# A change to a kernel

A Trainium2 kernel in raw Bass. Each change is traced through the code before it is run; then its result is given, and at the end why.

## The inputs

The reference program's inputs, by name, type and shape:

~~~text
L0_attn_x: float32 [2, 1024, 128]
L0_attn_w_qkv: float32 [384, 128]
L0_attn_w_out: float32 [128, 128]
L0_attn_b_out: float32 [128]
L0_ffn_Wg: float32 [128, 8]
L0_ffn_w1: float32 [128, 512]
L0_ffn_w2: float32 [512, 128]
L1_attn_in_proj_w: float32 [512, 128]
L1_attn_in_proj_b: float32 [512]
L1_attn_conv_w: float32 [256, 1, 4]
L1_attn_conv_b: float32 [256]
L1_attn_x_proj_w: float32 [40, 256]
L1_attn_dt_proj_w: float32 [256, 8]
L1_attn_dt_proj_b: float32 [256]
L1_attn_A_log: float32 [256, 16]
L1_attn_D_param: float32 [256]
L1_attn_out_proj_w: float32 [128, 256]
L1_attn_out_proj_b: float32 [128]
L1_ffn_w_up: float32 [512, 128]
L1_ffn_w_down: float32 [128, 512]
~~~

## The kernel

This version passes the check below. Parts that the changes do not touch are left out, as marked.

~~~python
from contextlib import ExitStack
import concourse.bass as bass
from concourse import mybir
F32 = mybir.dt.float32
BF16 = mybir.dt.bfloat16
ALU = mybir.AluOpType
ACT = mybir.ActivationFunctionType
AX = mybir.AxisListType
P = 128
CH = 512
TPC = CH // P
LN_EPS = 1e-5
RMS_EPS = 1e-8
F32_EPS = 1.1920928955078125e-07
MASKED = -1.0e30
FREE = 2
def macaron_kernel(nc, x_in, w_qkvT, w_outT, b_out, Wg, w1, w2, in_wT, in_b, conv_w, conv_b,
                   xp_wT, dt_wT, dt_b, A_log, D_param, op_wT, op_b, upT, downT, out):
    B, L, D = x_in.shape
    T = B * L
    NT = T // P
    NC = T // CH
    TPB = L // P
    E = Wg.shape[1]
    DFF = w1.shape[1]
    KB = DFF // P
    H, HD, WIN = 16, 8, 64
    JG = 4
    HPG = H // JG
    DI = in_wT.shape[1] // 2
    HV = DI // P
    DC = conv_w.shape[1]
    NS = A_log.shape[1]
    RK = dt_wT.shape[0]
# ... lines 35 to 37 left out
    with ExitStack() as ctx:
        def sb(name, shape, dt=F32):
            return ctx.enter_context(nc.sbuf_tensor(name, shape, dt))
        def sem(name):
            return ctx.enter_context(nc.semaphore(name))
# ... lines 43 to 58 left out
        alog = sb("alog", [P, HV * NS])
        aneg = sb("aneg", [P, HV * NS])
# ... lines 61 to 65 left out
        ones = sb("ones", [P, P])
# ... lines 67 to 80 left out
        rr = sb("rr", [P, TPC])
        nscale = sb("nscale", [P, TPC])
        xn = sb("xn", [P, CH])
        xT = sb("xT", [P, CH])
        hT = sb("hT", [P, KB, CH])
        hsq = sb("hsq", [P, KB, CH])
        top = sb("top", [P, TPC, 8])
        topd = sb("topd", [P, TPC, 8])
        tope = sb("tope", [P, TPC, 8])
        gz = sb("gz", [P, 8, TPC])
        g12 = sb("g12", [P, TPC, 2])
        gn = sb("gn", [P, TPC, 2])
        gs = sb("gs", [P, TPC])
        aw = sb("aw", [P, DFF])
        asum = sb("asum", [P, 2])
        thr = sb("thr", [P, 4])
# ... lines 97 to 124 left out
        bank = [ctx.enter_context(nc.psum_tensor(f"bank{i}", [P, 512], F32)) for i in range(4)]
        bk45 = ctx.enter_context(nc.psum_tensor("bk45", [P, 1024], F32))
        bk67 = ctx.enter_context(nc.psum_tensor("bk67", [P, 1024], F32))
        psT, psD = bk45[:, 0:512], bk45[:, 512:1024]
        psG, psQ = bk67[:, 0:512], bk67[:, 512:1024]
        w_in = sem("w_in")
        x_inp = sem("x_inp")
# ... lines 132 to 136 left out
        set_pe = sem("set_pe")
        set_act = sem("set_act")
        set_dve = sem("set_dve")
        set_dve_step = sem("set_dve_step")
        out_done = sem("out_done")
        def layer_norm_semaphores(name, ternary=False):
            return {
                "stats": sem(name + "_stats"),
# ... lines 145 to 149 left out
                "xpose": sem(name + "_xpose"),
            }
        class Ffn:
            def __init__(self, name, ternary, w_up, w_down, func):
                self.ternary, self.w_up, self.w_down, self.func = ternary, w_up, w_down, func
                self.ln = layer_norm_semaphores(name, ternary)
                self.xn, self.xpose = self.ln["xn"], self.ln["xpose"]
                self.xT = sem(name + "_xT")
                self.up = sem(name + "_up")
                self.h = sem(name + "_h")
                self.gstep = sem(name + "_gstep")
                self.down = sem(name + "_down")
                self.xupd = sem(name + "_xupd")
                if ternary:
                    self.hsq = sem(name + "_hsq")
                    self.ssq = sem(name + "_ssq")
                    self.gsum = sem(name + "_gsum")
                    self.rms = sem(name + "_rms")
                else:
                    self.logit = sem(name + "_logit")
                    self.topd = sem(name + "_topd")
                    self.tope = sem(name + "_tope")
                    self.scale = sem(name + "_scale")
        moe0 = Ffn("moe0", False, w1s, w2s, ACT.Relu)
        moe1 = Ffn("moe1", False, w1s, w2s, ACT.Relu)
        ter0 = Ffn("ter0", True, wup, wdn, ACT.Gelu)
        ter1 = Ffn("ter1", True, wup, wdn, ACT.Gelu)
        at = {k: sem("at_" + k) for k in (
            "xw", "xsh", "qkv", "qk", "v", "s", "max", "nmax", "exp",
            "rden", "p", "pt", "pts", "pvg", "pv", "cx", "op", "xupd", "ksh")} | layer_norm_semaphores("at")
        m1 = {k: sem("m1_" + k) for k in (
            "xT", "proj", "xb", "cstep", "conv", "u", "g")} | layer_norm_semaphores("m1")
        m2 = {k: sem("m2_" + k) for k in (
            "xp", "s3step", "r3", "xd", "dt", "ea", "eb", "ln", "dstep", "delta",
# ... lines 184 to 188 left out
        def xs(tok0, n):
            return x[:, bass.ds(tok0, n)]
        carried = [0]
        def carry_wait_vector():
            carried[0] += 1
            nc.vector.tensor_copy(carrier[:, carried[0]:carried[0] + 1], half[:, 0:1])
        def stepper(eng, s, base):
            count = [0]
            def link(ins):
                count[0] += 1
                ins.then_inc(s, 1)
                eng.wait_ge(s, base + count[0])
            return link
        LN_DVE = {False: 1, True: 4}
        def ln_stats(dve, r, idx, tok0, nt, ternary):
            link = stepper(dve, r["ln_step"], idx * LN_DVE[ternary])
            for i in range(nt):
                last = nc.vector.bn_stats(stats[:, i, :], xs(tok0 + i * D, D))
            link(last)
            carry_wait_vector()
            for i in range(nt):
                last = nc.vector.bn_aggr(mv[:, i, :], stats[:, i, :])
            last.then_inc(r["stats"], 1)
        def ln_apply(dve, r, idx, tok0, nt, ternary):
            dve.wait_ge(r["rstd"], idx + 1)
            scale = powers[:, 0:nt]
            if ternary:
                link = stepper(dve, r["ln_step"], idx * LN_DVE[ternary] + 1)
                link(nc.vector.tensor_tensor(rr[:, 0:nt], powers[:, TPC:TPC + nt], powers[:, 0:nt], ALU.mult))
                carry_wait_vector()
                nc.vector.tensor_scalar(rr[:, 0:nt], rr[:, 0:nt], RMS_EPS, None, ALU.add).then_inc(r["ln_step"], 1)
                dve.wait_ge(r["ln_step"], idx * LN_DVE[ternary] + 3)
                nc.vector.reciprocal(sd[:, 0:nt], rr[:, 0:nt]).then_inc(r["ln_step"], 1)
                dve.wait_ge(r["ln_step"], idx * LN_DVE[ternary] + 4)
                scale = nscale[:, 0:nt]
                nc.vector.tensor_tensor(scale, powers[:, 0:nt], sd[:, 0:nt], ALU.mult).then_inc(r["nscale"], 1)
                dve.wait_ge(r["nscale"], idx + 1)
            if not isinstance(idx, int) or idx > 0:
                dve.wait_ge(r["xpose"], idx)
            for i in range(nt):
                last = nc.vector.tensor_scalar(xn[:, i * D:(i + 1) * D], xs(tok0 + i * D, D), mv[:, i, 0:1],
                                               scale[:, i:i + 1], ALU.subtract, ALU.mult)
            last.then_inc(r["xn"], 1)
        def ln_pool(pool, r, idx, nt, ternary):
            pool.wait_ge(r["stats"], idx + 1)
            last = nc.gpsimd.tensor_tensor(veps[:, 0:nt], mv[:, 0:nt, 1], lneps[:, 0:nt], ALU.add)
            n = nt
            if ternary:
                last = nc.gpsimd.tensor_tensor(veps[:, TPC:2 * TPC], mv[:, :, 1], zeros[:, 0:TPC], ALU.add)
                n = 2 * TPC
            last.then_inc(r["veps"], 1)
            pool.wait_ge(r["veps"], idx + 1)
            nc.gpsimd.tensor_tensor(powers[:, 0:n], veps[:, 0:n], lnpow[:, 0:n], ALU.pow).then_inc(r["rstd"], 1)
        def ffn_vector(dve, f, before, count):
            dve.wait_ge(before, count)
            def gate(c):
                link = stepper(dve, f.gstep, c * 8)
                dve.wait_ge(f.logit, c + 1)
                carry_wait_vector()
                for i in range(TPC):
                    last = nc.vector.max(top[:, i, :], psG[:, i * 8:(i + 1) * 8])
                link(last)
                nc.vector.tensor_tensor(topd[:, :, :], top[:, :, :], top[:, :, 0:1].to_broadcast([P, TPC, 8]),
                                        ALU.subtract).then_inc(f.topd, 1)
                dve.wait_ge(f.tope, c + 1)
                link(nc.vector.tensor_reduce(gz[:, 0, :], tope[:, :, :], AX.X, ALU.add))
                link(nc.vector.reciprocal(gz[:, 1, :], gz[:, 0, :]))
                link(nc.vector.tensor_tensor(g12[:, :, :], tope[:, :, 0:2],
                                             gz[:, 1, :].rearrange("p (i o) -> p i o", o=1).to_broadcast([P, TPC, 2]),
                                             ALU.mult))
                link(nc.vector.tensor_tensor(gz[:, 2, :], g12[:, :, 0], g12[:, :, 1], ALU.add))
                link(nc.vector.tensor_scalar(gz[:, 3, :], gz[:, 2, :], F32_EPS, 2.0, ALU.max, ALU.mult))
                link(nc.vector.reciprocal(gz[:, 4, :], gz[:, 3, :]))
                link(nc.vector.tensor_tensor(gn[:, :, :], g12[:, :, :],
                                             gz[:, 4, :].rearrange("p (i o) -> p i o", o=1).to_broadcast([P, TPC, 2]),
                                             ALU.mult))
                nc.vector.tensor_tensor(gs[:, :], gn[:, :, 0], gn[:, :, 1], ALU.add).then_inc(f.scale, 1)
            def rms(c):
                link = stepper(dve, f.gstep, c * 2)
                dve.wait_ge(f.ssq, c + 1 + FREE)
                nc.vector.tensor_scalar(gz[:, 0, :], psG[:, 0:TPC], 1.0 / DFF, None, ALU.mult).then_inc(f.gsum, 1)
                dve.wait_ge(f.rms, c + 1)
                link(nc.vector.tensor_scalar(gz[:, 2, :], gz[:, 1, :], RMS_EPS, 2.0, ALU.add, ALU.mult))
                link(nc.vector.reciprocal(gs[:, :], gz[:, 2, :]))
            def update(c):
                dve.wait_ge(f.down, c + 1)
                if not f.ternary:
                    dve.wait_ge(f.scale, c + 1)
                for i in range(TPC):
                    at_ = c * CH + i * D
                    last = nc.vector.scalar_tensor_tensor(out=xs(at_, D), in0=psD[:, i * D:(i + 1) * D],
                                                          scalar=gs[:, i:i + 1], in1=xs(at_, D),
                                                          op0=ALU.mult, op1=ALU.add)
                last.then_inc(f.xupd, 1)
            side = rms if f.ternary else gate
            t_ = f.ternary
            ln_stats(dve, f.ln, 0, 0, TPC, t_)
            ln_apply(dve, f.ln, 0, 0, TPC, t_)
            ln_stats(dve, f.ln, 1, CH, TPC, t_)
            with dve.Fori(0, NC - 2) as c:
                ln_apply(dve, f.ln, c + 1, c * CH + CH, TPC, t_)
                ln_stats(dve, f.ln, c + 2, c * CH + 2 * CH, TPC, t_)
                side(c)
                update(c)
            ln_apply(dve, f.ln, NC - 1, (NC - 1) * CH, TPC, t_)
            for c in range(NC - 2, NC):
                side(c)
                update(c)
        def ffn_pool(pool, f):
            def squares(c):
                for k in range(KB):
                    pool.wait_ge(f.h, c * KB + k + 1)
                    if not isinstance(c, int) or c > 0:
                        pool.wait_ge(f.ssq, c + FREE)
                    nc.gpsimd.tensor_tensor(hsq[:, k, :], hT[:, k, :], hT[:, k, :], ALU.mult).then_inc(f.hsq, 1)
            def root(c):
                pool.wait_ge(f.gsum, c + 1)
                nc.gpsimd.tensor_tensor(gz[:, 1, :], gz[:, 0, :], half[:, 0:TPC], ALU.pow).then_inc(f.rms, 1)
            ln_pool(pool, f.ln, 0, TPC, f.ternary)
            ln_pool(pool, f.ln, 1, TPC, f.ternary)
            with pool.Fori(0, NC - 2) as c:
                if f.ternary:
                    squares(c)
                ln_pool(pool, f.ln, c + 2, TPC, f.ternary)
                if f.ternary:
                    root(c)
            if f.ternary:
                for c in range(NC - 2, NC):
                    squares(c)
                    root(c)
        def transposes(pe, xn_s, xpose_s, xT_s, idx):
            pe.wait_ge(xn_s, idx + 1)
            if not isinstance(idx, int) or idx > 0:
                pe.wait_ge(xT_s, idx)
            for i in range(TPC):
                last = nc.tensor.transpose(psT[:, i * P:(i + 1) * P], xn[:, i * P:(i + 1) * P], ident[:, :])
            last.then_inc(xpose_s, 1)
        def ffn_tensor(pe, f):
            def up(c):
                pe.wait_ge(f.xT, c + 1)
                if not f.ternary:
                    if not isinstance(c, int) or c > 0:
                        pe.wait_ge(f.topd, c + FREE)
                    for i in range(TPC):
                        last = nc.tensor.matmul(psG[:, i * 8:(i + 1) * 8], xT[:, i * P:(i + 1) * P], wg[:, :],
                                                start=True, stop=True)
                    last.then_inc(f.logit, 1)
                for k in range(KB):
                    nc.tensor.matmul(bank[k][:, :], f.w_up[:, k * P:(k + 1) * P], xT[:, :],
                                     start=True, stop=True).then_inc(f.up, 1)
            def down(c):
                if not isinstance(c, int) or c > 0:
                    pe.wait_ge(f.xupd, c + FREE)
                for k in range(KB):
                    pe.wait_ge(f.h, c * KB + k + 1)
                    for i in range(TPC):
                        last = nc.tensor.matmul(psD[:, i * P:(i + 1) * P], hT[:, k, i * P:(i + 1) * P],
                                                f.w_down[:, k, :], start=(k == 0 and i == 0), stop=(k == KB - 1),
                                                skip_group_check=True)
                last.then_inc(f.down, 1)
                if f.ternary:
                    for k in range(KB):
                        pe.wait_ge(f.hsq, c * KB + k + 1)
                        for i in range(TPC):
                            last = nc.tensor.matmul(psG[:, i:i + 1], hsq[:, k, i * P:(i + 1) * P], ones[:, 0:1],
                                                    start=(k == 0 and i == 0), stop=(k == KB - 1),
                                                    skip_group_check=True)
                    last.then_inc(f.ssq, 1)
            transposes(pe, f.xn, f.xpose, f.xT, 0)
            with pe.Fori(0, NC - 1) as c:
                up(c)
                transposes(pe, f.xn, f.xpose, f.xT, c + 1)
                down(c)
            up(NC - 1)
            down(NC - 1)
        def copy_xT(act, xpose_s, xT_s, used_s, used, idx):
            act.wait_ge(xpose_s, idx + 1)
            if not isinstance(idx, int) or idx > 0:
                act.wait_ge(used_s, used)
            nc.scalar.copy(xT[:, :], psT).then_inc(xT_s, 1)
        def ffn_scalar(act, f):
            def hidden(c):
                for k in range(KB):
                    act.wait_ge(f.up, c * KB + k + 1)
                    nc.scalar.activation(hT[:, k, :], bank[k][:, :], f.func).then_inc(f.h, 1)
            def gate(c):
                act.wait_ge(f.topd, c + 1 + FREE)
                nc.scalar.activation(tope[:, :, :], topd[:, :, :], ACT.Exp).then_inc(f.tope, 1)
            if f.ternary:
                nc.scalar.preload_act_table(f.func)
            copy_xT(act, f.xpose, f.xT, f.up, 0, 0)
            with act.Fori(0, NC - 1) as c:
                hidden(c)
                copy_xT(act, f.xpose, f.xT, f.up, (c + 1) * KB, c + 1)
                if not f.ternary:
                    gate(c)
            hidden(NC - 1)
            if not f.ternary:
                gate(NC - 1)
        def is_tile(t):
            return not isinstance(t, int) or 0 <= t < NT
        def after(t):
            return not isinstance(t, int) or t >= 0
        def over_tiles(eng, body):
            body(0, 0)
            body(1, 1)
            with eng.Fori(0, NT // 2 - 2) as pair:
                for q in range(2):
                    body(pair * 2 + 2 + q, q)
            for t in range(NT - 2, NT + 2):
                body(t, t % 2)
        psX, psP = psQ[:, 0:P], psQ[:, P:2 * P]
        def attn_vector(dve):
            dve.wait_ge(moe0.xupd, NC + FREE)
            def context(t):
                dve.wait_ge(at["pv"], t + 1)
                nc.vector.tensor_copy(cxT[:, :], psD).then_inc(at["cx"], 1)
            def maxima(t, j):
                heads = slice(j * HPG, (j + 1) * HPG)
                dve.wait_ge(at["s"], t * JG + j + 1)
                nc.vector.tensor_reduce(smax[:, heads], bank[j][:, :].rearrange("p (a k) -> p a k", a=HPG),
                                        AX.X, ALU.max).then_inc(at["max"], 1)
                dve.wait_ge(at["max"], t * JG + j + 1)
                nc.vector.tensor_scalar(nmax[:, heads], smax[:, heads], -1.0, None, ALU.mult).then_inc(at["nmax"], 1)
            def sums(t, j):
                heads = slice(j * HPG, (j + 1) * HPG)
                dve.wait_ge(at["exp"], t * JG + j + 1)
                nc.vector.reciprocal(rden[:, heads], den[:, heads]).then_inc(at["rden"], 1)
            def copy_qk(t):
                dve.wait_ge(at["qkv"], t + 1)
                if after(t - 1):
                    dve.wait_ge(at["s"], t * JG)
                    nc.vector.tensor_copy(kT[:, 0:64], kT[:, P:P + 64]).then_inc(at["ksh"], 1)
                for a in range(HPG):
                    nc.vector.tensor_scalar(qm[:, a, :], psQ[:, 0:P], qmask[:, a:a + 1], None, ALU.mult)
                if after(t - 1):
                    dve.wait_ge(at["ksh"], t)
                nc.vector.tensor_copy(kT[:, 64:64 + P], psQ[:, P:2 * P]).then_inc(at["qk"], 1)
            def copy_v(t, q):
                if after(t - 2):
                    dve.wait_ge(at["pv"], t - 1)
                nc.vector.tensor_copy(va[:, q, :, :, 0:HD], psQ[:, 2 * P:4 * P].rearrange(
                    "p (s h e) -> p s h e", s=2, e=HD)).then_inc(at["v"], 1)
            def update(t):
                dve.wait_ge(at["op"], t + 1)
                nc.vector.tensor_tensor(xs(t * D, D), psP, xs(t * D, D), ALU.add).then_inc(at["xupd"], 1)
            def body(t, q):
                if after(t - 2):
                    context(t - 2)
                if is_tile(t + 1):
                    ln_stats(dve, at, t + 1, t * D + D, 1, False)
                if is_tile(t):
                    maxima(t, 0)
                if is_tile(t + 1):
                    ln_apply(dve, at, t + 1, t * D + D, 1, False)
                if is_tile(t):
                    maxima(t, 1)
                    sums(t, 0)
                if after(t - 2):
                    update(t - 2)
                if is_tile(t):
                    maxima(t, 2)
                    sums(t, 1)
                    maxima(t, 3)
                if is_tile(t + 1):
                    copy_qk(t + 1)
                if is_tile(t):
                    sums(t, 2)
                    sums(t, 3)
                if is_tile(t + 1):
                    copy_v(t + 1, 1 - q)
            ln_stats(dve, at, 0, 0, 1, False)
            ln_apply(dve, at, 0, 0, 1, False)
            dve.wait_ge(set_attn, 1)
            copy_qk(0)
            copy_v(0, 0)
            over_tiles(dve, body)
        def attn_pool(pool):
            ln_pool(pool, at, 0, 1, False)
            def tile(t):
                if is_tile(t + 1):
                    ln_pool(pool, at, t + 1, 1, False)
                for j in range(JG):
                    probs = ssub[:, j, :].rearrange("p (a k) -> p a k", a=HPG)
                    r = rden[:, j * HPG:(j + 1) * HPG].rearrange("p (a o) -> p a o", o=1).to_broadcast([P, HPG, P])
                    pool.wait_ge(at["rden"], t * JG + j + 1)
                    nc.gpsimd.tensor_tensor(probs, probs, r, ALU.mult).then_inc(at["p"], 1)
            with pool.Fori(0, NT - 1) as t:
                tile(t)
            tile(NT - 1)
        def attn_tensor(pe):
            psPT = [psT, psG]
            def bank_free(t):
                if after(t - 1):
                    pe.wait_ge(at["qk"], t)
                    pe.wait_ge(at["v"], t)
            def xpose(t):
                pe.wait_ge(at["xn"], t + 1)
                if after(t - 3):
                    pe.wait_ge(at["xupd"], t - 2)
                bank_free(t)
                nc.tensor.transpose(psX, xn[:, 0:P], ident[:, :]).then_inc(at["xpose"], 1)
            def qkv(t):
                pe.wait_ge(at["xw"], t + 1)
# ... lines 493 to 527 left out
            def values(t, q, j):
# ... lines 529 to 541 left out
                else:
                    last.then_inc(at["pvg"], 1)
            def body(t, q):
                if is_tile(t - 1):
                    prob_t(t - 1, 0)
                    prob_t(t - 1, 1)
                if is_tile(t):
                    scores(t, 0)
                if after(t - 2):
                    project(t - 2)
                if is_tile(t - 1):
                    values(t - 1, 1 - q, 0)
                    prob_t(t - 1, 2)
                    values(t - 1, 1 - q, 1)
                    prob_t(t - 1, 3)
                if is_tile(t + 1):
                    xpose(t + 1)
                if is_tile(t):
                    scores(t, 2)
                if is_tile(t + 1):
                    qkv(t + 1)
                if is_tile(t - 1):
                    values(t - 1, 1 - q, 2)
                    values(t - 1, 1 - q, 3)
            def project(t):
                pe.wait_ge(at["cx"], t + 1)
                bank_free(min(t + 3, NT) if isinstance(t, int) else t + 3)
                for j in range(JG):
                    nc.tensor.matmul(psP, cxT[:, j * P:(j + 1) * P], wo[:, j, :], start=(j == 0), stop=False)
                nc.tensor.matmul(psP, ones[0:1, :], bo[0:1, :], start=False, stop=True).then_inc(at["op"], 1)
            xpose(0)
            qkv(0)
            over_tiles(pe, body)
        def attn_scalar(act):
            psPT = [psT, psG]
            def copy_x(t):
                if not isinstance(t, int) or t > 0:
                    act.wait_ge(at["qkv"], t)
                    nc.scalar.copy(xw[:, 0:64], xw[:, P:P + 64]).then_inc(at["xsh"], 1)
                    act.wait_ge(at["xsh"], t)
                act.wait_ge(at["xpose"], t + 1)
                nc.scalar.copy(xw[:, 64:64 + P], psX).then_inc(at["xw"], 1)
            def probs(t, j):
                act.wait_ge(at["nmax"], t * JG + j + 1)
                if after(t - 1):
                    act.wait_ge(at["pt"], t * JG - JG + j + 1)
                for a in range(HPG):
                    h = j * HPG + a
                    last = nc.scalar.activation(ssub[:, j, a * P:(a + 1) * P], bank[j][:, a * P:(a + 1) * P],
                                                ACT.Exp, bias=nmax[:, h:h + 1], accum_out=den[:, h:h + 1])
                last.then_inc(at["exp"], 1)
            def probs_t(t, j):
                act.wait_ge(at["pt"], t * JG + j + 1)
                if j >= 2:
                    act.wait_ge(at["pvg"], t * (JG - 1) + j - 1)
                elif not isinstance(t, int) or t > 0:
                    act.wait_ge(at["pv"], t)
                nc.scalar.copy(pT[:, j % 2, :], psPT[j % 2]).then_inc(at["pts"], 1)
            def body(t, q):
                before, here, behind = is_tile(t - 1), is_tile(t), is_tile(t + 1)
                if before:
                    probs_t(t - 1, 0)
                    probs_t(t - 1, 1)
                if here:
                    probs(t, 0)
                if before:
                    probs_t(t - 1, 2)
                if here:
                    probs(t, 1)
                if before:
                    probs_t(t - 1, 3)
                if behind:
                    copy_x(t + 1)
                if here:
                    probs(t, 2)
                if here:
                    probs(t, 3)
            copy_x(0)
            over_tiles(act, body)
        CPB = L // CH
        PROJ = 2 * HV
        def ssm1_vector(dve):
            dve.wait_ge(ter0.xupd, NC + FREE)
            def ln(c):
                ln_stats(dve, m1, c, c * CH, TPC, False)
                ln_apply(dve, m1, c, c * CH, TPC, False)
            def conv(c, r):
                link = stepper(dve, m1["cstep"], c * (DC - 1))
                dve.wait_ge(m1["xb"], (c + 1) * HV + FREE)
                if not isinstance(c, int) or c > 0:
                    dve.wait_ge(m1["u"], c + FREE)
                for k in range(DC):
                    for h in range(HV):
                        src = xb[:, r, h, k:k + CH]
                        if k == 0:
                            last = nc.vector.tensor_scalar(cacc[:, h, :], src, cw[:, h, k:k + 1], cb[:, h:h + 1],
                                                           ALU.mult, ALU.add)
                        else:
                            last = nc.vector.scalar_tensor_tensor(out=cacc[:, h, :], in0=src, scalar=cw[:, h, k:k + 1],
                                                                  in1=cacc[:, h, :], op0=ALU.mult, op1=ALU.add)
                    if k < DC - 1:
                        link(last)
                last.then_inc(m1["conv"], 1)
            ln(0)
            with dve.Fori(0, B - 1) as b:
                for r in range(CPB):
                    ln(b * CPB + r + 1)
                    conv(b * CPB + r, r)
            c0 = (B - 1) * CPB
            for r in range(CPB):
                if r < CPB - 1:
                    ln(c0 + r + 1)
                conv(c0 + r, r)
        def ssm1_pool(pool):
            with pool.Fori(0, NC) as c:
                ln_pool(pool, m1, c, TPC, False)
        def ssm1_tensor(pe):
            def proj(c):
                pe.wait_ge(m1["xT"], c + 1)
                if not isinstance(c, int) or c > 0:
                    pe.wait_ge(m1["xb"], c * HV + FREE)
                    pe.wait_ge(m1["g"], c + FREE)
                for k in range(PROJ):
                    nc.tensor.matmul(bank[k][:, :], win[:, k * P:(k + 1) * P], xT[:, :],
                                     start=True, stop=True).then_inc(m1["proj"], 1)
            transposes(pe, m1["xn"], m1["xpose"], m1["xT"], 0)
            with pe.Fori(0, NC - 1) as c:
                proj(c)
                transposes(pe, m1["xn"], m1["xpose"], m1["xT"], c + 1)
            proj(NC - 1)
        def ssm1_scalar(act):
            def chunk(c, r, last):
                if r > 0:
                    act.wait_ge(m1["xb"], c * HV + FREE)
                    for h in range(HV):
                        i = nc.scalar.copy(xb[:, r, h, 0:DC - 1], xb[:, r - 1, h, CH:CH + DC - 1])
                for h in range(HV):
                    act.wait_ge(m1["proj"], c * PROJ + h + 1)
                    nc.scalar.activation(xb[:, r, h, DC - 1:], bank[h][:, :], ACT.Identity,
                                         bias=bin_[:, h:h + 1]).then_inc(m1["xb"], 1)
                act.wait_ge(m1["proj"], (c + 1) * PROJ)
                for h in range(HV):
                    i = nc.scalar.activation(g[:, h, bass.ds(c * CH, CH)], bank[HV + h][:, :], ACT.Silu,
                                             bias=bin_[:, HV + h:HV + h + 1])
                i.then_inc(m1["g"], 1)
                if not last:
                    copy_xT(act, m1["xpose"], m1["xT"], m1["proj"], (c + 1) * PROJ, c + 1)
                act.wait_ge(m1["conv"], c + 1)
                for h in range(HV):
                    i = nc.scalar.activation(u[:, h, bass.ds(c * CH, CH)], cacc[:, h, :], ACT.Silu)
                i.then_inc(m1["u"], 1)
            nc.scalar.preload_act_table(ACT.Silu)
            copy_xT(act, m1["xpose"], m1["xT"], m1["proj"], 0, 0)
# ... lines 695 to 699 left out
        def ssm2_vector(dve):
            with dve.Fori(0, B) as b:
# ... lines 702 to 716 left out
                link(nc.vector.tensor_scalar(ea[:, :, :], eb[:, :, :], 1.0, -1.0, ALU.add, ALU.add))
                dve.wait_ge(m2["ln"], b + 1)
                link(nc.vector.tensor_tensor(delta[:, :, :], delta[:, :, :], du[:, :, :], ALU.add))
                link(nc.vector.tensor_tensor(eb[:, :, :], eb[:, :, :], ea[:, :, :], ALU.subtract))
                link(nc.vector.tensor_tensor(delta[:, :, :], delta[:, :, :], eb[:, :, :], ALU.add))
                nc.vector.tensor_tensor(du[:, :, :], delta[:, :, :], u[:, :, bass.ds(b * L, L)],
                                        ALU.mult).then_inc(m2["delta"], 1)
                dve.wait_ge(m2["delta"], b + 1)
                carry_wait_vector()
                with dve.Fori(0, NS // 2) as pair:
                    for q in range(2):
# ... lines 728 to 733 left out
                        for h in range(HV):
# ... lines 735 to 737 left out
                            nc.vector.tensor_tensor_scan(hst[q][:, h, :], dA[q][:, h, :], dBu[:, h, :], 0.0,
                                                         ALU.mult, ALU.add).then_inc(scanned[h], 1)
                for h in range(HV):
                    dve.wait_ge(reduced[h], (b + 1) * NS + FREE)
# ... lines 742 to 745 left out
                dve.wait_ge(m2["op"], b + 1)
                nc.vector.tensor_tensor(xs(b * L, L), bk45[:, :], xs(b * L, L), ALU.add).then_inc(m2["xupd"], 1)
        def ssm2_pool(pool):
            with pool.Fori(0, B) as b:
                with pool.Fori(0, NS // 2) as pair:
                    for q in range(2):
                        k = b * NS + pair * 2 + q
                        pool.wait_ge(m2["Cs"], k + 1 + FREE)
                        for h in range(HV):
                            pool.wait_ge(scanned[h], k + 1 + FREE)
                            pool.wait_ge(reduced[h], k + FREE)
                            nc.gpsimd.tensor_tensor(hC[:, h, :], hst[q][:, h, :], Cs[:, q, :], ALU.mult
                                                    ).then_inc(hC_done[h], 1)
        def ssm2_tensor(pe):
            pe.wait_ge(m1["u"], NC + FREE)
            with pe.Fori(0, B) as b:
                pe.wait_ge(m2["xupd"], b + FREE)
                for r in range(CPB):
                    for h in range(HV):
# ... lines 765 to 818 left out
        def ssm2_scalar(act):
            nc.scalar.preload_act_table_set("natural_log_exp_and_others")
            with act.Fori(0, B) as b:
# ... lines 822 to 830 left out
                act.wait_ge(m2["ea"], b + 1)
                nc.scalar.activation(eb[:, :, :], ea[:, :, :], ACT.Exp, scale=-1.0).then_inc(m2["eb"], 1)
                act.wait_ge(m2["eb"], b + 1)
                nc.scalar.activation(du[:, :, :], eb[:, :, :], ACT.Ln, bias=1.0).then_inc(m2["ln"], 1)
                act.wait_ge(m2["delta"], b + 1)
                with act.Fori(0, NS // 2) as pair:
                    for q in range(2):
                        n = pair * 2 + q
                        k = b * NS + n
                        for h in range(HV):
                            act.wait_ge(scanned[h], k - 1 + FREE)
                            nc.scalar.activation(dA[q][:, h, :], delta[:, h, :], ACT.Exp,
                                                 scale=aneg[:, bass.ds(n + h * NS, 1)]).then_inc(dA_done[h], 1)
                        act.wait_ge(m2["C"], k + 1)
                        for h in range(HV):
                            act.wait_ge(hC_done[h], k - 1 + FREE)
                        nc.scalar.copy(Cs[:, q, :], bk67[:, :]).then_inc(m2["Cs"], 1)
        def weights_vector(dve):
            dve.wait_ge(w_in, 16 * len(loads))
            link = stepper(dve, set_dve_step, 0)
            nc.vector.tensor_reduce(asum[:, 0:1], wup[:, :], AX.X, ALU.add, apply_absolute_value=True)
            link(nc.vector.tensor_reduce(asum[:, 1:2], wdn[:, :, :], AX.XY, ALU.add, apply_absolute_value=True))
            dve.wait_ge(set_act, 1)
            nc.vector.tensor_scalar(aneg[:, :], aneg[:, :], -1.0, None, ALU.mult)
            for h in range(HV):
                nc.vector.tensor_scalar(diagD[:, h, :], ident[:, :], dpar[:, h:h + 1], None, ALU.mult)
            dve.wait_ge(set_pe, 1)
            nc.vector.tensor_scalar(thr[:, 0:2], psG[:, 0:2], 0.5 / (DFF * D), None, ALU.mult)
            link(nc.vector.tensor_scalar(thr[:, 2:4], psG[:, 0:2], -0.5 / (DFF * D), None, ALU.mult))
            for i, w in enumerate((wup[:, :], wdn[:, :, :].rearrange("p k n -> p (k n)"))):
                link(nc.vector.tensor_scalar(aw[:, :], w, thr[:, i:i + 1], None, ALU.is_gt))
                link(nc.vector.scalar_tensor_tensor(out=w, in0=w, scalar=thr[:, 2 + i:3 + i], in1=aw[:, :],
                                                    op0=ALU.is_lt, op1=ALU.subtract))
                last = nc.vector.tensor_scalar(w, w, -1.0, None, ALU.mult)
            last.then_inc(set_dve, 1)
        credited = [m1["xb"], m1["u"], m1["g"], m2["xupd"], m2["mul"], m2["Cs"]] + scanned + hC_done + reduced
# ... lines 867 to 871 left out
        loads = [
            (wqkv[:, :], w_qkvT), (bo[:, :], b_out.rearrange("(o n) -> o n", o=1)),
            (wup[:, :], upT), (wdn[:, :, :], downT.rearrange("(k p) n -> p k n", p=P)),
            (win[:, :], in_wT), (bin_[:, :], in_b),
            (cw[:, :, :], conv_w.rearrange("(h p) k -> p h k", p=P)), (cb[:, :], conv_b),
            (wdt[KS3:KS3 + RK, :], dt_wT), (bdt[:, :], dt_b),
# ... lines 878 to 890 left out
        def _(sp):
            for c in range(NC):
                sp.dma_start(x[:, c * CH:(c + 1) * CH].rearrange("p (t d) -> p t d", d=D),
                             x_src[:, c * TPC:(c + 1) * TPC, :]).then_inc(x_inp, 16)
            sp.wait_ge(set_pool, 1)
            for dst, src in loads:
                sp.dma_start(dst, src).then_inc(w_in, 16)
            for s in credited:
                sp.sem_inc(s, FREE)
            for c in range(NC):
                sp.wait_ge(ter1.xupd, c + 1 + FREE)
                sp.dma_start(x_dst[:, c * TPC:(c + 1) * TPC, :],
                             x[:, c * CH:(c + 1) * CH].rearrange("p (t d) -> p t d", d=D)).then_inc(out_done, 16)
            sp.wait_ge(out_done, 16 * NC)
        @block.gpsimd
        def _(pool):
            link = stepper(pool, set_pool_step, 0)
            def select(t, op, fill, base, pattern, mult):
                link(nc.gpsimd.affine_select(out=t, in_=t, compare_op=op, fill=fill, base=base, pattern=pattern,
                                             channel_multiplier=mult))
            link(nc.gpsimd.memset(lnpow[:, 0:TPC], -0.5))
            link(nc.gpsimd.memset(lnpow[:, TPC:], 0.5))
            link(nc.gpsimd.memset(half[:, :], 0.5))
            link(nc.gpsimd.memset(lneps[:, :], LN_EPS))
            link(nc.gpsimd.memset(zeros[:, :], 0.0))
            link(nc.gpsimd.memset(ident[:, :], 0.0))
            select(ident[:, :], ALU.not_equal, 1.0, 0, [[-1, P]], 1)
            link(nc.gpsimd.memset(wo[:, :, :], 0.0))
            nc.gpsimd.memset(ones[:, :], 1.0).then_inc(set_pool, 1)
            ffn_pool(pool, moe0)
            link(nc.gpsimd.memset(identb[:, :], 0.0))
            select(identb[:, :], ALU.not_equal, 1.0, 0, [[-1, P]], 1)
            link(nc.gpsimd.memset(qmask[:, :], HD ** -0.5))
            for j in range(JG):
                select(qmask[32 * j:32 * j + 32, :], ALU.is_ge, 0.0, 0, [[-HD, HPG]], 1)
            for j in range(JG):
                select(qmask[32 * j:32 * j + 32, :], ALU.is_ge, 0.0, HD - 1, [[HD, HPG]], -1)
            link(nc.gpsimd.memset(mask[:, :, :], 0.0))
            for s in range(2):
                select(mask[64 * s:64 * s + 64, :, :], ALU.is_gt, MASKED, 0, [[0, NT], [1, P]], -1)
            for s in range(2):
                select(mask[64 * s:64 * s + 64, :, :], ALU.is_ge, MASKED, 64, [[0, NT], [-1, P]], 1)
            for b in range(B):
                link(nc.gpsimd.memset(mask[0:64, b * TPB, 0:64], MASKED))
            link(nc.gpsimd.memset(xw[:, :], 0.0))
            link(nc.gpsimd.memset(kT[:, :], 0.0))
            nc.gpsimd.memset(va[:, :, :, :, :], 1.0).then_inc(set_attn, 1)
            attn_pool(pool)
            link(nc.gpsimd.memset(xb[:, :, :, :], 0.0))
            link(nc.gpsimd.memset(sel[:, :, :], 0.0))
            for r in range(2):
                select(sel[:, :, :], ALU.not_equal, 1.0, -2 * NS * r, [[-1, 2 * NS], [0, P]], 1)
            nc.gpsimd.affine_select(out=sel[:, :, :], in_=sel[:, :, :], compare_op=ALU.not_equal, fill=1.0,
                                    base=-4 * NS, pattern=[[-1, 2 * NS], [0, P]],
                                    channel_multiplier=1).then_inc(set_ssm, 1)
            ffn_pool(pool, moe1)
            ffn_pool(pool, ter0)
            ssm1_pool(pool)
            ssm2_pool(pool)
            ffn_pool(pool, ter1)
        @block.scalar
        def _(act):
            for dst, src in first_loads:
                act.dma_start(dst, src).then_inc(w_moe, 16)
            act.preload_act_table(ACT.Exp)
            ffn_scalar(act, moe0)
            act.wait_ge(w_in, 16 * len(loads))
            nc.scalar.activation(aneg[:, :], alog[:, :], ACT.Exp).then_inc(set_act, 1)
            act.wait_ge(set_attn, 1)
            attn_scalar(act)
            ffn_scalar(act, moe1)
            ffn_scalar(act, ter0)
            act.wait_ge(set_ssm, 1)
            ssm1_scalar(act)
            ssm2_scalar(act)
            ffn_scalar(act, ter1)
        @block.vector
        def _(dve):
            dve.wait_ge(set_pool, 1)
            ffn_vector(dve, moe0, x_inp, 16 * NC)
            weights_vector(dve)
            attn_vector(dve)
            ffn_vector(dve, moe1, at["xupd"], NT)
            ffn_vector(dve, ter0, moe1.xupd, NC + FREE)
            ssm1_vector(dve)
            ssm2_vector(dve)
            ffn_vector(dve, ter1, m2["xupd"], B + FREE)
        @block.tensor
        def _(pe):
            pe.wait_ge(w_moe, 16 * len(first_loads))
            pe.wait_ge(set_pool, 1)
            ffn_tensor(pe, moe0)
            pe.wait_ge(set_dve_step, 1)
            nc.tensor.matmul(psG[:, 0:2], ones[:, :], asum[:, :], start=True, stop=True).then_inc(set_pe, 1)
            pe.wait_ge(set_dve, 1)
            pe.wait_ge(w_in, 16 * len(loads))
            pe.wait_ge(set_attn, 1)
            attn_tensor(pe)
            ffn_tensor(pe, moe1)
            ffn_tensor(pe, ter0)
            pe.wait_ge(set_ssm, 1)
            ssm1_tensor(pe)
            ssm2_tensor(pe)
            ffn_tensor(pe, ter1)
def kernel(**inputs):
# ... lines 996 to 999 left out
    def turned(name):
        return _np.ascontiguousarray(_np.asarray(inputs[name]).T)
    def plain(name):
        return _np.ascontiguousarray(inputs[name])
    def columns(name):
        return _np.ascontiguousarray(_np.asarray(inputs[name]).reshape(-1, P).T)
# ... lines 1006 to 1018 left out
    args = [nc.dram_tensor(f"in_{n}_dram", a.shape, _mybir.dt.from_np(a.dtype), kind="ExternalInput").ap()
            for n, a in ins]
    x0 = ins[0][1]
    args.append(nc.dram_tensor("out_dram", x0.shape, _mybir.dt.from_np(x0.dtype), kind="ExternalOutput").ap())
# ... lines 1023 to 1026 left out
~~~

## The check

Each version is built for the chip and then run in the instruction-level simulator with its race detector on. The run must end, and the outputs must be finite and agree with the reference within bounds. A version can fail by a data race, a semaphore race, a deadlock, NaN or inf, wrong values, a read of memory that it has not written, or a refusal by the build. The simulator fills memory that was never written with NaN and refuses most reads of bytes that still belong to an earlier tile.

## Change 1, to the kernel above

~~~diff
--- before.py
+++ after.py
@@ -84,6 +84,7 @@
         xT = sb("xT", [P, CH])
         hT = sb("hT", [P, KB, CH])
         hsq = sb("hsq", [P, KB, CH])
+        hsum = sb("hsum", [P, CH])
         top = sb("top", [P, TPC, 8])
         topd = sb("topd", [P, TPC, 8])
         tope = sb("tope", [P, TPC, 8])
@@ -162,6 +163,7 @@
                 self.xupd = sem(name + "_xupd")
                 if ternary:
                     self.hsq = sem(name + "_hsq")
+                    self.hsum = sem(name + "_hsum")
                     self.ssq = sem(name + "_ssq")
                     self.gsum = sem(name + "_gsum")
                     self.rms = sem(name + "_rms")
@@ -239,8 +241,10 @@
             last.then_inc(r["veps"], 1)
             pool.wait_ge(r["veps"], idx + 1)
             nc.gpsimd.tensor_tensor(powers[:, 0:n], veps[:, 0:n], lnpow[:, 0:n], ALU.pow).then_inc(r["rstd"], 1)
-        def ffn_vector(dve, f, before, count):
-            dve.wait_ge(before, count)
+        def ffn_start(dve, f):
+            ln_stats(dve, f.ln, 0, 0, TPC, f.ternary)
+            ln_apply(dve, f.ln, 0, 0, TPC, f.ternary)
+        def ffn_vector(dve, f, middle, start_next):
             def gate(c):
                 link = stepper(dve, f.gstep, c * 8)
                 dve.wait_ge(f.logit, c + 1)
@@ -265,6 +269,9 @@
                 nc.vector.tensor_tensor(gs[:, :], gn[:, :, 0], gn[:, :, 1], ALU.add).then_inc(f.scale, 1)
             def rms(c):
                 link = stepper(dve, f.gstep, c * 2)
+                dve.wait_ge(f.hsq, c * KB + KB)
+                nc.vector.tensor_reduce(hsum[:, :], hsq[:, :, :].rearrange("p k n -> p n k"), AX.X, ALU.add
+                                        ).then_inc(f.hsum, 1)
                 dve.wait_ge(f.ssq, c + 1 + FREE)
                 nc.vector.tensor_scalar(gz[:, 0, :], psG[:, 0:TPC], 1.0 / DFF, None, ALU.mult).then_inc(f.gsum, 1)
                 dve.wait_ge(f.rms, c + 1)
@@ -282,8 +289,6 @@
                 last.then_inc(f.xupd, 1)
             side = rms if f.ternary else gate
             t_ = f.ternary
-            ln_stats(dve, f.ln, 0, 0, TPC, t_)
-            ln_apply(dve, f.ln, 0, 0, TPC, t_)
             ln_stats(dve, f.ln, 1, CH, TPC, t_)
             with dve.Fori(0, NC - 2) as c:
                 ln_apply(dve, f.ln, c + 1, c * CH + CH, TPC, t_)
@@ -291,9 +296,16 @@
                 side(c)
                 update(c)
             ln_apply(dve, f.ln, NC - 1, (NC - 1) * CH, TPC, t_)
-            for c in range(NC - 2, NC):
-                side(c)
-                update(c)
+            side(NC - 2)
+            update(NC - 2)
+            if start_next:
+                dve.wait_ge(f.xupd, NC - 1 + FREE)
+                dve.wait_ge(f.xpose, NC)
+                start_next(dve)
+            if middle:
+                middle(dve)
+            side(NC - 1)
+            update(NC - 1)
         def ffn_pool(pool, f):
             def squares(c):
                 for k in range(KB):
@@ -323,7 +335,7 @@
             for i in range(TPC):
                 last = nc.tensor.transpose(psT[:, i * P:(i + 1) * P], xn[:, i * P:(i + 1) * P], ident[:, :])
             last.then_inc(xpose_s, 1)
-        def ffn_tensor(pe, f):
+        def ffn_tensor(pe, f, middle=None):
             def up(c):
                 pe.wait_ge(f.xT, c + 1)
                 if not f.ternary:
@@ -347,12 +359,10 @@
                                                 skip_group_check=True)
                 last.then_inc(f.down, 1)
                 if f.ternary:
-                    for k in range(KB):
-                        pe.wait_ge(f.hsq, c * KB + k + 1)
-                        for i in range(TPC):
-                            last = nc.tensor.matmul(psG[:, i:i + 1], hsq[:, k, i * P:(i + 1) * P], ones[:, 0:1],
-                                                    start=(k == 0 and i == 0), stop=(k == KB - 1),
-                                                    skip_group_check=True)
+                    pe.wait_ge(f.hsum, c + 1)
+                    for i in range(TPC):
+                        last = nc.tensor.matmul(psG[:, i:i + 1], hsum[:, i * P:(i + 1) * P], ones[:, 0:1],
+                                                start=True, stop=True)
                     last.then_inc(f.ssq, 1)
             transposes(pe, f.xn, f.xpose, f.xT, 0)
             with pe.Fori(0, NC - 1) as c:
@@ -360,13 +370,15 @@
                 transposes(pe, f.xn, f.xpose, f.xT, c + 1)
                 down(c)
             up(NC - 1)
+            if middle:
+                middle(pe)
             down(NC - 1)
         def copy_xT(act, xpose_s, xT_s, used_s, used, idx):
             act.wait_ge(xpose_s, idx + 1)
             if not isinstance(idx, int) or idx > 0:
                 act.wait_ge(used_s, used)
             nc.scalar.copy(xT[:, :], psT).then_inc(xT_s, 1)
-        def ffn_scalar(act, f):
+        def ffn_scalar(act, f, middle=None):
             def hidden(c):
                 for k in range(KB):
                     act.wait_ge(f.up, c * KB + k + 1)
@@ -382,6 +394,8 @@
                 copy_xT(act, f.xpose, f.xT, f.up, (c + 1) * KB, c + 1)
                 if not f.ternary:
                     gate(c)
+            if middle:
+                middle(act)
             hidden(NC - 1)
             if not f.ternary:
                 gate(NC - 1)
@@ -389,16 +403,23 @@
             return not isinstance(t, int) or 0 <= t < NT
         def after(t):
             return not isinstance(t, int) or t >= 0
-        def over_tiles(eng, body):
+        def over_tiles(eng, body, start_next=None):
             body(0, 0)
             body(1, 1)
             with eng.Fori(0, NT // 2 - 2) as pair:
                 for q in range(2):
                     body(pair * 2 + 2 + q, q)
             for t in range(NT - 2, NT + 2):
+                if t == NT and start_next:
+                    eng.wait_ge(at["xupd"], NT - 2)
+                    eng.wait_ge(at["xpose"], NT)
+                    start_next(eng)
                 body(t, t % 2)
         psX, psP = psQ[:, 0:P], psQ[:, P:2 * P]
-        def attn_vector(dve):
+        def attn_start(dve):
+            ln_stats(dve, at, 0, 0, 1, False)
+            ln_apply(dve, at, 0, 0, 1, False)
+        def attn_vector(dve, start_next):
             dve.wait_ge(moe0.xupd, NC + FREE)
             def context(t):
                 dve.wait_ge(at["pv"], t + 1)
@@ -457,12 +478,10 @@
                     sums(t, 3)
                 if is_tile(t + 1):
                     copy_v(t + 1, 1 - q)
-            ln_stats(dve, at, 0, 0, 1, False)
-            ln_apply(dve, at, 0, 0, 1, False)
             dve.wait_ge(set_attn, 1)
             copy_qk(0)
             copy_v(0, 0)
-            over_tiles(dve, body)
+            over_tiles(dve, body, start_next)
         def attn_pool(pool):
             ln_pool(pool, at, 0, 1, False)
             def tile(t):
@@ -620,11 +639,11 @@
             over_tiles(act, body)
         CPB = L // CH
         PROJ = 2 * HV
+        def ssm1_ln(dve, c):
+            ln_stats(dve, m1, c, c * CH, TPC, False)
+            ln_apply(dve, m1, c, c * CH, TPC, False)
         def ssm1_vector(dve):
             dve.wait_ge(ter0.xupd, NC + FREE)
-            def ln(c):
-                ln_stats(dve, m1, c, c * CH, TPC, False)
-                ln_apply(dve, m1, c, c * CH, TPC, False)
             def conv(c, r):
                 link = stepper(dve, m1["cstep"], c * (DC - 1))
                 dve.wait_ge(m1["xb"], (c + 1) * HV + FREE)
@@ -642,15 +661,14 @@
                     if k < DC - 1:
                         link(last)
                 last.then_inc(m1["conv"], 1)
-            ln(0)
             with dve.Fori(0, B - 1) as b:
                 for r in range(CPB):
-                    ln(b * CPB + r + 1)
+                    ssm1_ln(dve, b * CPB + r + 1)
                     conv(b * CPB + r, r)
             c0 = (B - 1) * CPB
             for r in range(CPB):
                 if r < CPB - 1:
-                    ln(c0 + r + 1)
+                    ssm1_ln(dve, c0 + r + 1)
                 conv(c0 + r, r)
         def ssm1_pool(pool):
             with pool.Fori(0, NC) as c:
@@ -845,6 +863,12 @@
                         for h in range(HV):
                             act.wait_ge(hC_done[h], k - 1 + FREE)
                         nc.scalar.copy(Cs[:, q, :], bk67[:, :]).then_inc(m2["Cs"], 1)
+        def weights_scalar(act):
+            act.wait_ge(w_in, 16 * len(loads))
+            nc.scalar.activation(aneg[:, :], alog[:, :], ACT.Exp).then_inc(set_act, 1)
+        def weights_tensor(pe):
+            pe.wait_ge(set_dve_step, 1)
+            nc.tensor.matmul(psQ[:, 0:2], ones[:, :], asum[:, :], start=True, stop=True).then_inc(set_pe, 1)
         def weights_vector(dve):
             dve.wait_ge(w_in, 16 * len(loads))
             link = stepper(dve, set_dve_step, 0)
@@ -855,8 +879,8 @@
             for h in range(HV):
                 nc.vector.tensor_scalar(diagD[:, h, :], ident[:, :], dpar[:, h:h + 1], None, ALU.mult)
             dve.wait_ge(set_pe, 1)
-            nc.vector.tensor_scalar(thr[:, 0:2], psG[:, 0:2], 0.5 / (DFF * D), None, ALU.mult)
-            link(nc.vector.tensor_scalar(thr[:, 2:4], psG[:, 0:2], -0.5 / (DFF * D), None, ALU.mult))
+            nc.vector.tensor_scalar(thr[:, 0:2], psQ[:, 0:2], 0.5 / (DFF * D), None, ALU.mult)
+            link(nc.vector.tensor_scalar(thr[:, 2:4], psQ[:, 0:2], -0.5 / (DFF * D), None, ALU.mult))
             for i, w in enumerate((wup[:, :], wdn[:, :, :].rearrange("p k n -> p (k n)"))):
                 link(nc.vector.tensor_scalar(aw[:, :], w, thr[:, i:i + 1], None, ALU.is_gt))
                 link(nc.vector.scalar_tensor_tensor(out=w, in0=w, scalar=thr[:, 2 + i:3 + i], in1=aw[:, :],
@@ -953,9 +977,7 @@
             for dst, src in first_loads:
                 act.dma_start(dst, src).then_inc(w_moe, 16)
             act.preload_act_table(ACT.Exp)
-            ffn_scalar(act, moe0)
-            act.wait_ge(w_in, 16 * len(loads))
-            nc.scalar.activation(aneg[:, :], alog[:, :], ACT.Exp).then_inc(set_act, 1)
+            ffn_scalar(act, moe0, weights_scalar)
             act.wait_ge(set_attn, 1)
             attn_scalar(act)
             ffn_scalar(act, moe1)
@@ -967,21 +989,24 @@
         @block.vector
         def _(dve):
             dve.wait_ge(set_pool, 1)
-            ffn_vector(dve, moe0, x_inp, 16 * NC)
-            weights_vector(dve)
-            attn_vector(dve)
-            ffn_vector(dve, moe1, at["xupd"], NT)
-            ffn_vector(dve, ter0, moe1.xupd, NC + FREE)
+            dve.wait_ge(x_inp, 16 * NC)
+            ffn_start(dve, moe0)
+            ffn_vector(dve, moe0, weights_vector, attn_start)
+            attn_vector(dve, lambda e: ffn_start(e, moe1))
+            dve.wait_ge(at["xupd"], NT)
+            ffn_vector(dve, moe1, None, lambda e: ffn_start(e, ter0))
+            dve.wait_ge(moe1.xupd, NC + FREE)
+            ffn_vector(dve, ter0, None, lambda e: ssm1_ln(e, 0))
             ssm1_vector(dve)
             ssm2_vector(dve)
-            ffn_vector(dve, ter1, m2["xupd"], B + FREE)
+            dve.wait_ge(m2["xupd"], B + FREE)
+            ffn_start(dve, ter1)
+            ffn_vector(dve, ter1, None, None)
         @block.tensor
         def _(pe):
             pe.wait_ge(w_moe, 16 * len(first_loads))
             pe.wait_ge(set_pool, 1)
-            ffn_tensor(pe, moe0)
-            pe.wait_ge(set_dve_step, 1)
-            nc.tensor.matmul(psG[:, 0:2], ones[:, :], asum[:, :], start=True, stop=True).then_inc(set_pe, 1)
+            ffn_tensor(pe, moe0, weights_tensor)
             pe.wait_ge(set_dve, 1)
             pe.wait_ge(w_in, 16 * len(loads))
             pe.wait_ge(set_attn, 1)
~~~

### Trace

1. Hunks in the diff's order.
- Adds `hsum` [P, 512] F32, and `f.hsum` for each ternary Ffn.
- `ffn_vector` loses `wait_ge(before, count)`, and also the chunk-0 LayerNorm, which moves into `ffn_start`. It gains `middle` and `start_next`.
- `rms` gains a reduce of `hsq` into `hsum`.
- The tail becomes side/update(NC-2), waits on `xupd` and `xpose`, `start_next`, `middle`, side/update(NC-1).
- `ffn_tensor` sums `hsum` with 4 matmuls in place of 16 over `hsq`; it and `ffn_scalar` gain `middle` before the last `down` and `hidden`.
- `over_tiles` takes `start_next` at t == NT; `attn_start` and `ssm1_ln` are split out.
- The weights matmul moves from psG to psQ and into moe0's tail.
- The call sites of the vector, scalar and tensor blocks follow. `ffn_pool`, `attn_pool`, `ssm1_pool` and the gpsimd block are unaltered.

2. Is `hsum` written and ordered before it is read? DVE waits `f.hsq >= c*KB + KB`, so at c = 0 all four Pool squares have finished. The view "p k n -> p n k" gives [P, 512, 4], and reducing the last axis gives [P, 512], matching `hsum`. Operands are F32 in SBUF, legal for VectorE. PE waits `f.hsum >= c + 1`. Closed by that wait.

3. Can `hsq` or `hsum` be overwritten early? Pool's squares(c+1) wait `f.ssq >= c + 1 + FREE`; that increment follows the matmuls, which follow the reduce. DVE rewrites `hsum` in rms(c+1), after its own wait `f.ssq >= c + 1 + FREE` in rms(c). Both reuses are covered.

4. Do four `start=True` matmuls in psG harm each other? Each writes one column in a single step. The Trainium skill's PSUM page says the first-matmul flag clears status bits, not data, and nothing accumulates later, so columns 0 to 3 survive. psG is rewritten only after the next `hsum` increment, later on DVE than the gsum/rms round trip that followed the read.

5. moe0 with `attn_start`. DVE waits `f.xupd >= NC - 1 + FREE` and `f.xpose >= NC`, so chunk 0 is updated and `xn` is free. `ln_apply(at, 0)` then waits `at["rstd"] >= 1`. Pool's moe0 program is only `ln_pool` calls, the last needing stats NC, already incremented. Its masks and memsets need no other engine; then `attn_pool` runs `ln_pool(pool, at, 0, ...)`. DVE proceeds.

6. moe0's middle. DVE waits `set_act`; ACT reaches `weights_scalar` after gate(NC-2), whose `topd` precedes `start_next` on DVE. PE reaches `weights_tensor` after up(NC-1) and waits `set_dve_step`, incremented by DVE's second reduce. DVE then gets `set_pe`. Does the matmul disturb the NC-1 logits? They lie in psG, and psQ is the other half of `bk67`, so another 2 KiB bank. PE also waits `set_dve` before attention writes psQ. No cycle or overlap here.

7. Attention with moe1's start. Before body(NT), DVE has run update up to tile NT-3, hence `xupd = NT - 2`; PE's xpose(NT-1) is in body(NT-2). So both waits can be met. `ln_apply(moe1, 0)` needs Pool past tile(NT-1), which waits `rden` up to NT*JG; those sums ended in body(NT-1). Pool then fills `xb` and `sel` and reaches `ffn_pool(pool, moe1)`. This start completes. Parts of `attn_tensor` are left out, so its wait on `pts` is not judged.

8. moe1 with ter0's start. Pool's `ffn_pool(moe1)` is again only `ln_pool` calls, so it is in `ffn_pool(ter0)` at `ln_pool(ter0, 0)`, and rstd arrives. Could PE's ter0 down(0) overwrite psD before moe1's last update reads it, since `f.xupd` is credited? In the PE loop transposes(c+1) precedes down(c), and it waits `ter0.xn >= 2`, which DVE gives only after moe1's update(NC-1). Closed there.

9. ter0 with `lambda e: ssm1_ln(e, 0)`. Unlike the earlier cases, the phase being left is ternary, so Pool still has work for its last chunk. DVE order in the tail: rms(NC-2), update(NC-2), the two waits, then `ssm1_ln(dve, 0)`, then rms(NC-1).
- `ln_stats` increments `m1["stats"]` to 1.
- `ln_apply` executes `dve.wait_ge(r["rstd"], idx + 1)`: `m1["rstd"] >= 1`.
- That increment is the `pow` at the end of `ln_pool(pool, m1, 0, ...)`, called in `ssm1_pool`, which follows `ffn_pool(pool, ter0)`.

10. Where is Pool then? Its ter0 tail is `for c in range(NC - 2, NC): squares(c); root(c)`. root(NC-2) needs `gsum >= NC - 1`, given by rms(NC-2). squares(NC-1) needs `f.h` and `ssq >= NC - 1 + FREE`; both arrive. root(NC-1) then executes `pool.wait_ge(f.gsum, c + 1)`, that is gsum >= NC. The only increment of gsum is in `rms`; after rms(NC-2) it stands at NC-1, and the next is in rms(NC-1), behind the blocked `ln_apply` on DVE.

11. Can anything break that loop? A credit would have to raise `gsum` or `m1["rstd"]`. The waits on both are written without `FREE`, and the printed part of `credited` names neither; its continuation is left out, but such a credit would contradict these uncredited counts. PE's down(NC-1) waits `hsum >= NC`, also from rms(NC-1), so it cannot help. Pool issues its instructions in program order, so `ln_pool(m1, 0)` cannot pass root(NC-1).

12. Remaining places. ter1 has no `start_next`. `carry_wait_vector` is traced as many times as before, so `carrier` need not grow. `hsum` adds 2 KiB and two semaphores; growth is small.

13. Forecast: the cycle of steps 9 and 10 is met on every schedule. DVE waits for m1's rstd from Pool, and Pool waits for ter0's gsum from DVE. No race or wrong value was found earlier in the run, so the first failure should be a deadlock at the end of ter0.

Verdict before the run: it deadlocks (chance of passing: 3 in 100).

### Result

The version deadlocked.

~~~text
DeadlockException: Deadlock detected!
simulate(): machine quiescent with 31 timeline(s) still parked — deadlock:
  core 0 I-100: parked on SemWait { wait: SyncWait { sync_type: semaphore, id: 174, ant_name: Some("ter1_xupd"), wait_mode: sem_ge_imm, wait_value: Some(3), wait_reg: None }, receive_overhead_ns: 0 }
  core 0 I-2225: parked on SemWait { wait: SyncWait { sync_type: semaphore, id: 215, ant_name: Some("m1_rstd"), wait_mode: sem_ge_imm, wait_value: Some(1), wait_reg: None }, receive_overhead_ns: 7 }
  core 0 I-359: parked on SemWait { wait: SyncWait { sync_type: semaphore, id: 160, ant_name: Some("ter0_gsum"), wait_mode: sem_ge_imm, wait_value: Some(4), wait_reg: None }, receive_overhead_ns: 35 }
[cut]
~~~

## Trying a fix

Steps 9 to 11 found this cycle. I-2225 is DVE's `m1_rstd` wait for 1 inside `ssm1_ln(e, 0)`; I-359 is Pool's `ter0_gsum` wait for 4, root(NC-1). Pool's first m1 LayerNorm must come before that root. I-100, on `ter1_xupd` for 3, only waits downstream.

~~~diff
--- before.py
+++ after.py
@@ -307,5 +307,5 @@
             side(NC - 1)
             update(NC - 1)
-        def ffn_pool(pool, f):
+        def ffn_pool(pool, f, middle=None):
             def squares(c):
                 for k in range(KB):
@@ -327,4 +327,6 @@
             if f.ternary:
                 for c in range(NC - 2, NC):
+                    if middle and c == NC - 1:
+                        middle(pool)
                     squares(c)
                     root(c)
@@ -672,6 +674,6 @@
                 conv(c0 + r, r)
         def ssm1_pool(pool):
-            with pool.Fori(0, NC) as c:
-                ln_pool(pool, m1, c, TPC, False)
+            with pool.Fori(0, NC - 1) as c:
+                ln_pool(pool, m1, c + 1, TPC, False)
         def ssm1_tensor(pe):
             def proj(c):
@@ -969,5 +971,5 @@
                                     channel_multiplier=1).then_inc(set_ssm, 1)
             ffn_pool(pool, moe1)
-            ffn_pool(pool, ter0)
+            ffn_pool(pool, ter0, lambda e: ln_pool(e, m1, 0, TPC, False))
             ssm1_pool(pool)
             ssm2_pool(pool)
~~~

After root(NC-2), Pool waits for m1 stats 1. DVE can give it, since update(NC-2) and the `xpose` wait need nothing from squares(NC-1). Pool then raises `m1_rstd`, and rms(NC-1) can follow. The m1 Pool calls still number NC, indices 0 to NC-1. `powers` is rewritten only after DVE's ter0 uses. No space or semaphore is added. The remaining risk is a fault in the SSM phases or ter1, which the deadlock kept from finishing. Chance of passing: 89 in 100.

The patched version passed the check.

The run confirms that the cycle is gone and that nothing after ter0 fails in the simulator; the patched version was not run on a chip. The patch cures the fault and keeps the early `ssm1_ln`. It gives up Pool's freedom to start squares(NC-1) before the m1 statistics arrive. By the code, the call could also stand between squares(NC-1) and root(NC-1), which no run tested.

## Why change 1 failed

The rule comes from the code: each engine's program is in order, so two engines hang when each waits for an increment that stands behind the other's wait. In the kernel before the change, `ln(0)` followed `dve.wait_ge(ter0.xupd, NC + FREE)`, so ter0's last `rms` had already run on DVE. A chip would hang too (not run); the Trainium skill's hang page names unsatisfiable semaphore waits as a cause.

The trace in hindsight. The forecast of a deadlock was right, and steps 9 and 10 decided it. Step 11 leaned on the left-out continuation of `credited`; the parked waits settle that no credit released either semaphore. Step 7 left the hidden `attn_tensor` waits open; the run got past attention into ter0, which settles them for the simulator. The `hsum` reuse, psG columns and psQ move of steps 2 to 6 remain in the patched version, which passed.

To carry over. When one engine's next-phase work is hoisted ahead of its last chunk, find the engine that must answer the wait inside it. Check that this engine's program reaches the answering increment before any wait that needs the postponed chunk, phase by phase, because here only the ternary phase gave Pool such a wait.
